# A change to a kernel

A Trainium2 kernel in raw Bass. Each change is traced through the code before it is run; then its result is given, and at the end why.

## The inputs

From the reference program:

~~~python
kernel_name = 'mk_gps_d2_gnn_r16_65ac3d'
~~~

The reference program's inputs, by name, type and shape:

~~~text
x: float32 [1250, 768]
src: int32 [21250]
dst: int32 [21250]
L0_gnn_W1: float32 [768, 768]
L0_gnn_a_src1: float32 [4, 192]
L0_gnn_a_dst1: float32 [4, 192]
L0_gnn_b1: float32 [768]
L0_gnn_W2: float32 [768, 768]
L0_gnn_a_src2: float32 [4, 192]
L0_gnn_a_dst2: float32 [4, 192]
L0_gnn_b2: float32 [768]
L0_mix_qkv_w: float32 [2304, 768]
L0_mix_qkv_b: float32 [2304]
L0_mix_proj_w: float32 [768, 768]
L0_mix_proj_b: float32 [768]
L0_mix_rf: float32 [256, 96]
L0_ffn_router_w: float32 [4, 768]
L0_ffn_router_b: float32 [4]
L0_ffn_w1: float32 [4, 768, 1536]
L0_ffn_b1: float32 [4, 1536]
L0_ffn_w2: float32 [4, 1536, 768]
L0_ffn_b2: float32 [4, 768]
L0_ffn_ln_g: float32 [768]
L0_ffn_ln_b: float32 [768]
L1_gnn_W1: float32 [768, 768]
L1_gnn_att_src1: float32 [768]
L1_gnn_att_dst1: float32 [768]
L1_gnn_b1: float32 [768]
L1_gnn_W2: float32 [768, 768]
L1_gnn_att_src2: float32 [768]
L1_gnn_att_dst2: float32 [768]
L1_gnn_b2: float32 [768]
L1_mix_Wq: float32 [768, 768]
L1_mix_bq: float32 [768]
L1_mix_Wk: float32 [768, 768]
L1_mix_bk: float32 [768]
L1_mix_Wv: float32 [768, 768]
L1_mix_bv: float32 [768]
L1_mix_Wo: float32 [768, 768]
L1_mix_bo: float32 [768]
L1_ffn_router_w: float32 [8, 768]
L1_ffn_w1: float32 [8, 128, 768]
L1_ffn_w2: float32 [8, 768, 128]
~~~

## The kernel

This version passes the check below. Parts that the changes do not touch are left out, as marked.

~~~python
import concourse.bass as bass
from concourse import mybir
from contextlib import ExitStack
F32 = mybir.dt.float32
BF16 = mybir.dt.bfloat16
U16 = mybir.dt.uint16
I32 = mybir.dt.int32
U32 = mybir.dt.uint32
ALU = mybir.AluOpType
ACT = mybir.ActivationFunctionType
AX = mybir.AxisListType.X
N, D = 1250, 768
T, NT = 125, 10
KD = D // 128
# ... lines 15 to 18 left out
CH = [(0, 500), (500, 500), (1000, 250)]
TG = [(0, 4), (4, 4), (8, 2)]
HALF = D // 2
TP = 112
CNT = 128 * 12500
NEG_BIG = -1.0e30
LN_EPS = 1e-5
SLOPE = 0.2
H0, C0 = 4, 192
MH, MD, RF = 8, 96, 256
# ... lines 29 to 32 left out
def front(layer):
    if layer > 1:
        seq = [("h", (t, 0)) for t in range(NT)] + [("asrow", 0)]
        for t in range(NT):
# ... lines 37 to 51 stand in the diff
        A.extend(("tr", stage, g, k) for g in groups for k in range(KD))
    def gat(layer):
        heads = H0 if layer < 2 else 1
        def rows(h):
# ... lines 56 to 72 left out
        for half in range(2):
# ... lines 74 to 79 left out
        V.extend((x, b, c) for x in "qk" for c in range(3))
    def norms(h):
        A.extend((x, h, c) for x in ("kn", "qn") for c in range(3))
    qk(0)
    for h in range(MH):
# ... lines 85 to 90 left out
            qk(BLOCK_AFTER[h])
        if h % 4 == 2:
# ... lines 93 to 101 stand in the diff
    turned("lnf")
    V.append(("logits",))
# ... lines 104 to 135 left out
def gps_kernel(nc, w, out):
    V_LIST, A_LIST = plan()
    V_AT = {name: i for i, name in enumerate(V_LIST)}
    A_AT = {name: i for i, name in enumerate(A_LIST)}
    counts = [nc.dram_tensor(f"count_matrix{i}", [CNT, 1], F32).ap() for i in range(2)]
    ct_dram = nc.dram_tensor("ct_saved", [T, NT * N], U16).ap()
    neg_dram = nc.dram_tensor("neg_saved", [T, NT * N], BF16).ap()
    res = [nc.dram_tensor(f"residual{i}", [N, D], F32).ap() for i in range(5)]
    XMID0, X1, X2, XMID1, X3 = range(5)
    ctx = ExitStack()
    with ctx:
        def sem(name):
            return ctx.enter_context(nc.semaphore(name))
        ARENA = 53200
        arena = ctx.enter_context(nc.sbuf_tensor("arena", [128, ARENA], F32))
        psum = ctx.enter_context(nc.psum_tensor("psum", [128, 8, 512], F32))
        BANKS_V = [psum[:, i, :] for i in range(VBANKS)]
        BANKS_A = [psum[:, VBANKS + i, :] for i in range(ABANKS)]
        def mem(at, *shape):
            n = 1
            for s in shape:
                n *= s
            assert at + n <= ARENA, (at, shape)
            v = arena[:, at:at + n]
            if len(shape) == 1:
                return v
            names = "abcd"[:len(shape)]
            return v.rearrange(f"p ({' '.join(names)}) -> p {' '.join(names)}",
                               **{k: s for k, s in zip(names[1:], shape[1:])})
        XT_AT, B_AT, C_AT, D_AT = 0, 7500, 15260, 22940
# ... lines 166 to 172 stand in the diff
        CT = arena[:, D_AT:D_AT + 6250].bitcast(U16).rearrange("p (a b) -> p a b", a=NT)
        W = mem(W_AT, KD, D)
        WS = mem(W_AT, KD, D + 2)
        WS8 = mem(W_AT, KD, D + 8)
        ROW = [mem(ROW_AT + i * D, D) for i in range(6)]
        used = [K_AT]
        def small(*shape):
            n = 1
            for s in shape:
                n *= s
            at = used[0]
            used[0] += n
            assert used[0] <= ROW_AT
            return mem(at, *shape) if shape else None
# ... lines 187 to 191 left out
        RSTD, NMR = small(NT), small(NT)
        VAR = small(NT)
        SC2 = small(2, H0, NT)
        ASC, ADC = SC2[:, 0], SC2[:, 1]
        AS2, MX, EM, P1C, P2C = (small(H0, NT) for _ in range(5))
# ... lines 197 to 212 left out
        IS = small(2, 4)
        B1C = small(2, HM)
        RW0 = small(KD, 4)
# ... lines 216 to 221 stand in the diff
        QK_AT = F_AT
        QKW = [mem(QK_AT + i * 1536, 2, KD, 128) for i in range(2)]
        QT, KT, Q2, K2 = (mem(QK_AT + 3072 + i * N, N) for i in range(4))
# ... lines 225 to 228 left out
        def in_d(*shape):
# ... lines 230 to 232 left out
            at = d[0]
# ... lines 234 to 242 left out
        SRCF, DSTF, KEY, SEEN, COUNT, FIRSTF, IDXE = (in_d(EC) for _ in range(7))
        IDX_I = in_d(EC).bitcast(I32)
        TRASHI, TRASH = in_d(1).bitcast(I32), in_d(1)
# ... lines 246 to 256 stand in the diff
        E2_AT = F_AT + 5000
# ... lines 258 to 269 stand in the diff
        HB = [mem(HB_AT + i * 3000, HM, 250) for i in range(2)]
        assert HB_AT + 6000 <= K_AT
        EB = mem(B_AT, HM, 250)
# ... lines 273 to 284 left out
        SLOT_1 = [mem(F_AT + 12014 + i * D, D) for i in range(2)]
# ... lines 286 to 302 left out
        v_filled, a_filled = sem("v_filled"), sem("a_filled")
        v_drained, a_drained = sem("v_drained"), sem("a_drained")
# ... lines 305 to 311 left out
        wv_loaded, qkw_loaded, wp_loaded = sem("wv_loaded"), [sem("qkw_loaded0"), sem("qkw_loaded1")], sem("wp_loaded")
# ... lines 313 to 315 left out
        slot_stored = [sem("residual_stored0"), sem("residual_stored1")]
        slot_done = sem("residual_done")
        count_loaded = [sem("counts_loaded0"), sem("counts_loaded1")]
        count_summed = sem("counts_summed")
        mask_saved = sem("mask_saved")
        max_done = sem("maxima_made")
# ... lines 322 to 332 stand in the diff
        y_stored = [sem(f"tiles_stored{i}") for i in range(5)]
        pooled, routed, gate_exp = sem("pooled"), sem("experts_chosen"), sem("gate_exp")
# ... lines 335 to 351 left out
        def _(pe):
# ... lines 353 to 361 left out
            def mm(o, lhsT, rhs, start, stop, share=False):
                return pe.matmul(o, lhsT, rhs, start=start, stop=stop, skip_group_check=share)
# ... lines 364 to 375 left out
            def natural_product(ring, name, weight, n, xt, blocks=KD, n0=0, tile=0):
                b = fill(ring, name)
                for k in range(blocks):
                    last = mm(b[0:T, 0:n], xt[:, k, tile * T:(tile + 1) * T], weight[:, k, n0:n0 + n],
                              k == 0, k == blocks - 1)
                last.then_inc(v_filled if ring == "V" else a_filled, 1)
# ... lines 382 to 402 left out
                    natural_product("V", ("v", t, half), W, HALF, XT, n0=half * HALF, tile=t)
# ... lines 404 to 426 left out
            for h in range(MH):
# ... lines 428 to 456 left out
                pe.wait_ge(a_drained, A_AT[("pq", h, 1, 2)] + 1)
                pe.wait_ge(v_drained, V_AT[("kv", h)] + 1)
                for i in range(2):
                    b = fill("V", ("num", h, i))
                    for j in range(5):
                        t = 5 * i + j
                        for m in range(2):
                            last = mm(b[0:T, j * 97:(j + 1) * 97], PQ[:, m, t * T:(t + 1) * T], KV0[:, m, :],
                                      m == 0, m == 1)
                    last.then_inc(v_filled, 1)
# ... lines 467 to 481 stand in the diff
                for q, (t0, n) in enumerate(TG):
                    b = fill("A", name + (q,))
                    for i in range(n):
# ... lines 485 to 496 stand in the diff
                        column_rows(("asrow", layer, i), ASC[:, i, :])
                    elif what == "h":
                        t, half = i
                        natural_product("A", ("h", layer) + i, weight, HALF + scores * (1 - half), XT,
                                        n0=half * (HALF + scores), tile=t)
                    elif what == "rows":
                        rows(layer, i)
            def gat4(layer):
                gat_front(layer)
                pe.wait_ge(a_drained, A_AT[("h", layer, NT - 1, 1)] + 1)
                for h in range(H0):
                    banks = [None] * 5
                    for j in range(NT):
                        n = (layer * H0 + h) * NT + j
                        pe.wait_ge(et_made, n + 1)
                        for t in range(NT):
# ... lines 513 to 519 stand in the diff
                        if j < NT - 1:
                            last.then_inc(et_used, 1)
                        if j in (3, 5) and h + 1 < H0:
                            rows(layer, h + 1, [j // 4])
            def rows(layer, h, parts=range(2)):
                pe.wait_ge(p_made, (0, H0, 2 * H0, 2 * H0 + 1)[layer] + h + 1)
                for i in parts:
                    column_rows(("p", layer, h, i), (P1C, P2C)[i][:, h, :])
            def gat1(layer):
                gat_front(layer)
                pe.wait_ge(a_drained, A_AT[("h", layer, NT - 1, 1)] + 1)
# ... lines 531 to 594 left out
                    natural_product("V", ("k1", t, half), WF[1], HALF, XT, n0=half * HALF, tile=t)
# ... lines 596 to 598 left out
                    natural_product("V", ("v1", t, half), WF[0], HALF, XT, n0=half * HALF, tile=t)
# ... lines 600 to 623 left out
                    natural_product("V", ("proj1", t, half), WF[1], HALF, AT, n0=half * HALF, tile=t)
# ... lines 625 to 681 left out
        def _(act):
            count = [0]
            own = [0]
            def bank(name):
                i = A_AT[name]
                assert i == count[0], (name, i, count[0])
                count[0] += 1
                return BANKS_A[i % ABANKS]
# ... lines 690 to 735 left out
            for h in range(MH):
# ... lines 737 to 743 left out
                for m in range(2):
                    for c, (n0, n) in enumerate(CH):
                        act.wait_ge(a_filled, A_AT[("pq", h, m, c)] + 1)
                        b = bank(("pq", h, m, c))
                        act.activation(PQ[:, m, n0:n0 + n], b[:, 0:n], ACT.Exp).then_inc(a_drained, 1)
# ... lines 749 to 752 left out
            turn("mix0", AT)
            def rows(layer, h, parts=range(2)):
                for i in parts:
# ... lines 756 to 762 stand in the diff
                n = layer * H0 * NT + i
                act.wait_ge(a_drained, A_AT[("p", layer, h, 1, 2)] + 1)
                m = n - 4
                if m >= 0:
                    ml, mh, mj = m // (H0 * NT), m // NT % H0, m % NT
                    if mj < NT - 1:
# ... lines 769 to 778 stand in the diff
            def step1(layer, i):
                n = 80 + (layer - 2) * 5 + i
                act.wait_ge(a_drained, A_AT[("p", layer, 0, 1, 2)] + 1)
                if i >= 2:
# ... lines 783 to 829 stand in the diff
                        step(layer, i)
                        done = i + 1
                for i in range(done, H0 * NT if layer < 2 else 5):
# ... lines 833 to 835 left out
                if layer == 3:
                    normalise(2, 0)
# ... lines 838 to 844 stand in the diff
                deviation(1, g)
# ... lines 846 to 851 left out
            act.activation(GATE[:, 1:2], LV[:, 1:2], ACT.Exp).then_inc(gate_exp, 1)
# ... lines 853 to 933 left out
        def _(dve):
            count = [0]
            own = [0]
            def bank(name):
                i = V_AT[name]
                assert i == count[0], (name, i, count[0])
                count[0] += 1
                return BANKS_V[i % VBANKS]
            def step(ins):
                ins.then_inc(dve_step, 1)
                own[0] += 1
                return own[0]
            def after(n):
                if n > 0:
                    dve.wait_ge(dve_step, n)
            def now(ins):
                after(step(ins))
# ... lines 951 to 1035 left out
            def qk(blk):
                g, r = divmod(blk, 3)
                part = slice(32 * r, 32 * r + 32)
                for i, x in enumerate("qk"):
                    for c, (n0, n) in enumerate(CH):
                        dve.wait_ge(v_filled, V_AT[(x, blk, c)] + 1)
                        b = bank((x, blk, c))
                        step(dve.tensor_scalar((QT, KT)[i][0:MD, n0:n0 + n], b[0:MD, 0:n],
# ... lines 1044 to 1049 stand in the diff
                dve.wait_ge(v_filled, V_AT[("kv", h)] + 1)
                b = bank(("kv", h))
# ... lines 1052 to 1054 left out
                for i in range(2):
                    dve.wait_ge(v_filled, V_AT[("num", h, i)] + 1)
                    b = bank(("num", h, i))
                    v = b[0:T, 0:485].rearrange("p (a b) -> p a b", a=5)
                    r = RS[0:T, 5 * i:5 * i + 5]
                    now(dve.tensor_scalar(r, v[:, :, MD], 1e-6, None, ALU.max))
# ... lines 1061 to 1159 stand in the diff
                        dve.wait_ge(v_filled, V_AT[("acc", layer, h, k)] + 1)
                        b = bank(("acc", layer, h, k))
# ... lines 1162 to 1164 left out
                        cols = slice(h * C0, (h + 1) * C0)
                        if layer == 0:
                            dve.tensor_tensor(Y[0:T, 2 * k:2 * k + 2, cols], v[:, :, 0:C0],
                                              r.unsqueeze(2).to_broadcast([T, 2, C0]), ALU.mult).then_inc(v_drained, 1)
# ... lines 1169 to 1195 left out
                for i in range(H0 * NT):
# ... lines 1197 to 1200 left out
                    dve.tensor_tensor(et, et, E24[n % 2][0:T], ALU.max).then_inc(larger_made, 1)
                    dve.wait_ge(larger_made, n + 1)
                    dve.scalar_tensor_tensor(et, et, 1.0, CT[0:T, j, :], ALU.min, ALU.mult).then_inc(et_made, 1)
                    if h > 0 and j == 1:
                        drain_head(h - 1)
                    if layer == 1 and h > 0 and 3 <= j < 8:
                        dve.wait_ge(v_drained, V_AT[("acc", layer, h - 1, 4)] + 1)
# ... lines 1208 to 1215 stand in the diff
                def larger(n, g):
                    dve.wait_ge(slopes_made, n + 1)
                    dve.tensor_tensor(ET1[g % 2][0:T], ET1[g % 2][0:T], E21[0:T], ALU.max).then_inc(larger_made, 1)
                def drain_group(g):
                    for tt in range(2):
                        t = 2 * g + tt
                        dve.wait_ge(v_filled, V_AT[("acc", layer, g, 2 * tt)] + 1)
                        b0 = bank(("acc", layer, g, 2 * tt))
                        dve.wait_ge(v_filled, V_AT[("acc", layer, g, 2 * tt + 1)] + 1)
# ... lines 1225 to 1436 left out
            for t in range(NT):
                for i in range(2):
# ... lines 1439 to 1443 left out
                    for s in range(2):
# ... lines 1445 to 1447 left out
                        if s == 0:
                            step(last)
# ... lines 1450 to 1456 stand in the diff
            b = bank(("router",))
            v = b[0:T, 0:NT * E1].rearrange("p (a b) -> p a b", a=NT)
            wide = lambda x: x[0:T].unsqueeze(2).to_broadcast([T, NT, E1])
            now(dve.tensor_reduce(RMX[0:T], v, AX, ALU.max))
            dve.tensor_tensor(PR[0:T], v, wide(RMX), ALU.subtract).then_inc(v_drained, 1)
            dve.wait_ge(v_drained, count[0])
            dve.engine_nop().then_inc(rl_made, 1)
# ... lines 1464 to 1509 left out
        def _(pool):
# ... lines 1511 to 1535 left out
            for c in range(EC):
# ... lines 1537 to 1539 left out
                if c >= 2:
# ... lines 1541 to 1547 stand in the diff
                pool.wait_ge(slot_stored[k], 320)
            pool.memset(V1[0:T, :, :, 128:129], 1.0).then_inc(kvb_zero, 1)
            pool.memset(KVB, 0.0).then_inc(kvb_zero, 1)
            pool.wait_ge(v_filled, V_AT[("proj1", NT - 1, 1)] + 1)
            pool.memset(HN1[0:T, :, D:D + 1], 1.0).then_inc(h_ones, 1)
# ... lines 1553 to 1558 left out
        def _(sp):
            def load(o, i, s):
                sp.dma_start(o, i).then_inc(s, 16)
            def tile_load(o, i, s):
                load(o[0:TP], i[0:TP], s)
                load(o[TP:T], i[TP:T], s)
            def row_load(k, name, s):
                load(ROW[k], w[name].to_broadcast([128, D]), s)
            def vf(name):
                sp.wait_ge(v_filled, V_AT[name] + 1)
            def af(name):
                sp.wait_ge(a_filled, A_AT[name] + 1)
# ... lines 1571 to 1582 left out
            def block_load(blk):
                g, r = divmod(blk, 3)
                load(QKW[blk % 2][:, :, :, 0:MD], w["mix0_qk"][4 * g + r], qkw_loaded[blk % 2])
                load(QKW[blk % 2][:, :, :, MD:128], w["mix0_qk"][4 * g + 3][:, :, :, 32 * r:32 * r + 32], qkw_loaded[blk % 2])
            block_load(0)
            block_load(1)
            sp.wait_ge(zeros_made, 1)
            for k in range(2):
                load(counts[k].rearrange("(p c n) o -> p c (n o)", p=128, c=NT),
# ... lines 1592 to 1606 stand in the diff
                def get(t):
                    n = n_pass * NT + t
                    tile_load(slots[n % 2], src[t * T:(t + 1) * T, :], slot_loaded[n % 2])
                get(0)
                get(1)
                beside(0)
                beside(1)
                for t in range(NT):
                    n = n_pass * NT + t
                    sp.wait_ge(slot_done, n + 1)
                    o = dst[t * T:(t + 1) * T, :]
                    tile_load(o, slots[n % 2], slot_stored[n % 2])
                    stores[n % 2] += 32
                    if t + 2 < NT:
                        sp.wait_ge(slot_stored[n % 2], stores[n % 2])
                        reused(t)
                        get(t + 2)
                        beside(t + 2)
                for k in range(2):
                    sp.wait_ge(slot_stored[k], stores[k])
# ... lines 1627 to 1630 left out
            def tiles_store(dst, i):
# ... lines 1632 to 1656 stand in the diff
                        af(("tr", stage, i // 2, KD - 1))
                    tile_load(NEG[:, 2 * i:2 * i + 2, :].rearrange("p a b -> p (a b)"), neg_dram[:, 2 * i * N:(2 * i + 2) * N],
# ... lines 1659 to 1661 left out
            sp.wait_ge(wa_made, 2)
            row_load(0, "ffn0_b", frow_loaded)
            sp.wait_ge(max_done, 2 * H0)
# ... lines 1665 to 1757 left out
    for i, (layer, n) in enumerate(((0, 1), (0, 2), (1, 1), (1, 2))):
# ... lines 1759 to 1778 left out
~~~

## The check

Each version is built for the chip and then run in the instruction-level simulator with its race detector on. The run must end, and the outputs must be finite and agree with the reference within bounds. A version can fail by a data race, a semaphore race, a deadlock, NaN or inf, wrong values, a read of memory that it has not written, or a refusal by the build. The simulator fills memory that was never written with NaN and refuses most reads of bytes that still belong to an earlier tile.

## Change 1, to the kernel above

~~~diff
--- before.py
+++ after.py
@@ -37,15 +37,20 @@
             seq.append(("h", (t, 1)))
             seq += {3: [("rows", 0), ("step", 0)], 7: [("step", 1)]}.get(t, [])
         return seq
+    if layer == 0:
+        seq = []
+        for t in range(NT):
+            seq.append(("h", (t, 1)))
+            seq += {4: [("rows", 0)], 5: [("step", 0)], 8: [("step", 1)]}.get(t, [])
+        return seq
     seq = [("h", (t, 0)) for t in range(NT)] + [("asrow", 0), ("asrow", 1)]
     for t in range(NT):
         seq.append(("h", (t, 1)))
-        seq += {3: [("asrow", 2)], 7: [("asrow", 3)]}.get(t, [])
-        if layer == 1:
-            seq += {5: [("rows", 0), ("step", 0)], 8: [("step", 1)]}.get(t, [])
-    if layer == 0:
-        seq.append(("rows", 0))
+        seq += {3: [("asrow", 2)], 5: [("rows", 0), ("step", 0)], 7: [("asrow", 3)], 8: [("step", 1)]}.get(t, [])
     return seq
+MASKS_BEHIND, LATE_MASKS = 4, 4
+ASROW_AFTER = {4: 2, 7: 3}
+MAXIMA_AFTER = {3: 2, 4: 4, 5: 4, 6: 4, 7: 4, 8: 4, 9: 18}
 def plan():
     V, A = [], []
     def turned(stage, groups=range(3)):
@@ -93,9 +98,20 @@
             norms(h + 1)
         V.extend(("num", h, i) for i in range(2))
     turned("mix0")
+    def asrow(h):
+        A.extend(("asrow", 0, h, q) for q in range(3))
     for t in range(NT):
+        A.append(("h", 0, t, 0))
+        if t >= MASKS_BEHIND:
+            V.extend(("mask", t - MASKS_BEHIND, g) for g in range(3))
+    asrow(0)
+    asrow(1)
+    for t in range(NT):
+        if t < LATE_MASKS:
+            V.extend(("mask", NT - LATE_MASKS + t, g) for g in range(3))
         V.extend(("proj", t, half) for half in range(2))
-        V.extend(("mask", t, g) for g in range(3))
+        if t in ASROW_AFTER:
+            asrow(ASROW_AFTER[t])
     gat(0)
     turned("gat0")
     gat(1)
@@ -166,7 +182,7 @@
         W_AT = D_AT + 6250
         F_AT = W_AT + KD * (D + 8)
         ROW_AT = ARENA - 6 * D
-        K_AT = ROW_AT - 838
+        K_AT = ROW_AT - 886
         XT = mem(XT_AT, KD, N)
         Y = mem(C_AT, NT, D)
         NEG = arena[:, C_AT:C_AT + 6250].bitcast(BF16).rearrange("p (a b) -> p a b", a=NT)
@@ -216,6 +232,7 @@
         RZ2 = small(2, 3, 2)
         BC = [small(KD) for _ in range(2)]
         POOL3 = small(KD, 3)
+        WA1S = small(KD, 2 * H0)
         STATS4 = ROW[5][:, 0:NT * H0 * 6].rearrange("p (a b c) -> p a b c", a=NT, b=H0)
         V0 = mem(B_AT, NT, MH, MD + 1)
         AT = mem(B_AT, KD, N)
@@ -246,11 +263,15 @@
         LOWER = in_d(T)
         EQ = [in_d(T) for _ in range(2)]
         EQL = [in_d(T) for _ in range(2)]
-        SLOT_M = [mem(F_AT + 5000 + i * D, D) for i in range(2)]
-        WG0 = mem(F_AT + 7500, KD, D + 8)
+        WP = mem(F_AT, KD, D)
+        CS = [mem(F_AT + 4608 + i * N, N) for i in range(2)]
+        CS_OTHER = mem(F_AT + 7108, N)
+        SLOT_M = [mem(F_AT + 8358 + i * D, D) for i in range(2)]
         ZERO = in_d(N)
         QT3, KT3 = ZERO, in_d(N)
         HN4 = mem(B_AT, NT, H0, C0 + 1)
+        HN_LOW, HN_HIGH = mem(F_AT + 9900, NT, 2, C0 + 1), mem(B_AT, NT, 2, C0 + 1)
+        assert F_AT + 13760 <= K_AT
         HN1 = mem(B_AT, NT, D + 1)
         ET4 = [mem(F_AT + i * N, N) for i in range(4)]
         ET1 = [mem(F_AT + i * 2500, NT, 250) for i in range(2)]
@@ -258,12 +279,23 @@
         E24 = [mem(E2_AT + i * N, N) for i in range(2)]
         E21 = mem(E2_AT, NT, 250)
         SUMS = [arena[:, ROW_AT + (2 + i) * D:ROW_AT + (3 + i) * D].bitcast(BF16)[:, 0:N] for i in range(2)]
-        PROW = [[mem(F_AT + 7500 + (2 * s + i) * N, N) for i in range(2)] for s in range(2)]
-        ASROW = [mem(F_AT + 12500, N), mem(F_AT + 3750, N)]
+        PROW_0 = [[mem(F_AT + 7500, N), mem(B_AT + 6360, N)], [mem(B_AT + 3860 + i * N, N) for i in range(2)]]
+        PROW_1 = [[mem(F_AT + 7500 + (2 * s + i) * N, N) for i in range(2)] for s in range(2)]
+        PROWS = [PROW_0, PROW_1, PROW_1, PROW_1]
+        ASROW_0 = [mem(C_AT + 6250, N), mem(ROW_AT, N)]
+        ASROW_1 = [mem(F_AT + 12500, N), mem(F_AT + 3750, N)]
+        ASROWS = [ASROW_0, ASROW_1, ASROW_1, ASROW_1]
         WA_PART = [[mem(F_AT + at + i * n, n) for i in range(2)]
-                   for at, n in ((12500, C0), (12500, C0), (9216, D), (10000, D))]
+                   for at, n in ((13132, C0), (13132, C0), (9216, D), (10000, D))]
         assert F_AT + 13750 <= K_AT
-        CS = [[mem(F_AT + (2 * s + i) * N, N) for i in range(2)] for s in range(2)]
+        def hn(layer, t, h):
+            if layer == 0:
+                return (HN_LOW if h < 2 else HN_HIGH)[0:T, t, h % 2, :]
+            return HN4[0:T, t, h, :]
+        def hn_pair(layer, t, half):
+            if layer == 0:
+                return (HN_LOW, HN_HIGH)[half][0:T, t, :, 0:C0]
+            return HN4[0:T, t, 2 * half:2 * half + 2, 0:C0]
         W1 = mem(D_AT, KD, HID)
         W2 = mem(D_AT + KD * HID, HM, D)
         HB_AT = D_AT + KD * HID + HM * D
@@ -322,11 +354,11 @@
         b1_loaded, lt8_made = sem("b1_loaded"), sem("lt8_made")
         neg_loaded, ct_loaded = [sem(f"neg_loaded{i}") for i in range(5)], sem("ct_loaded")
         norm_row_made = sem("norm_row_made")
-        wa_made = sem("score_weights_made")
+        wa_made, wa_kept = sem("score_weights_made"), sem("score_weights_kept")
         gw_loaded = [sem(f"gat_weight_loaded{i}") for i in range(4)]
         grow_loaded = [sem(f"gat_rows_loaded{i}") for i in range(4)]
         as_made, p_made, h_ones = sem("source_scores_made"), sem("target_scores_made"), sem("h_ones_made")
-        gatb_loaded = sem("gat1_bias_loaded")
+        gatb_loaded, bc_loaded = sem("gat1_bias_loaded"), sem("gat0_bias_loaded")
         slopes_made, larger_made = sem("slopes_made"), sem("larger_made")
         et_made, et_used = sem("weights_made"), sem("weights_used")
         y_loaded = [sem(f"tiles_loaded{i}") for i in range(5)]
@@ -467,15 +499,12 @@
             pe.wait_ge(v_drained, V_AT[("num", MH - 1, 1)] + 1)
             turn("mix0", Y, lambda t: None)
             turned("mix0")
-            pe.wait_ge(wp_loaded, 16)
-            for j in range(NT):
-                for half in range(2):
-                    natural_product("V", ("proj", j, half), W, HALF, AT, n0=half * HALF, tile=j)
+            def mask(j):
                 pe.wait_ge(count_summed, j + 1)
                 for g, (t0, n) in enumerate(TG):
                     b = fill("V", ("mask", j, g))
                     for i in range(n):
-                        last = pe.transpose(b[0:T, i * T:(i + 1) * T], CS[j % 2][0][0:T, (t0 + i) * T:(t0 + i + 1) * T],
+                        last = pe.transpose(b[0:T, i * T:(i + 1) * T], CS[j % 2][0:T, (t0 + i) * T:(t0 + i + 1) * T],
                                             IDENT[0:T, 0:T])
                     last.then_inc(v_filled, 1)
             def column_rows(name, col):
@@ -485,12 +514,29 @@
                         last = pe.transpose(b[:, i * T:(i + 1) * T], col[0:T, t0 + i:t0 + i + 1].to_broadcast([T, 128]),
                                             IDENT[0:T, 0:T])
                     last.then_inc(a_filled, 1)
+            pe.wait_ge(wa_made, 1)
+            pe.wait_ge(h_ones, 1)
+            for t in range(NT):
+                natural_product("A", ("h", 0, t, 0), WS8, HALF + 2 * H0, XT, tile=t)
+                if t >= MASKS_BEHIND:
+                    mask(t - MASKS_BEHIND)
+            pe.wait_ge(a_drained, A_AT[("h", 0, NT - 1, 0)] + 1)
+            column_rows(("asrow", 0, 0), ASC[:, 0, :])
+            column_rows(("asrow", 0, 1), ASC[:, 1, :])
+            pe.wait_ge(wp_loaded, 16)
+            for t in range(NT):
+                if t < LATE_MASKS:
+                    mask(NT - LATE_MASKS + t)
+                for half in range(2):
+                    natural_product("V", ("proj", t, half), WP, HALF, AT, n0=half * HALF, tile=t)
+                if t in ASROW_AFTER:
+                    column_rows(("asrow", 0, ASROW_AFTER[t]), ASC[:, ASROW_AFTER[t], :])
             def gat_front(layer):
                 heads = H0 if layer < 2 else 1
-                weight = (WG0, WS8, WS, WS)[layer]
+                weight = (WS8, WS8, WS, WS)[layer]
                 scores = 2 * heads
                 pe.wait_ge(wa_made, layer + 1)
-                pe.wait_ge(h_ones, 1 + layer // 2)
+                pe.wait_ge(h_ones, (2, 3, 4, 4)[layer])
                 for what, i in front(layer):
                     if what == "asrow":
                         pe.wait_ge(as_made, layer + 1)
@@ -513,7 +559,7 @@
                             if j == 0 and t % 2 == 0:
                                 banks[t // 2] = fill("V", ("acc", layer, h, t // 2))
                             o = banks[t // 2][0:T, (t % 2) * (C0 + 1):(t % 2 + 1) * (C0 + 1)]
-                            last = mm(o, ET4[n % 4][0:T, t * T:(t + 1) * T], HN4[0:T, j, h, :],
+                            last = mm(o, ET4[n % 4][0:T, t * T:(t + 1) * T], hn(layer, j, h),
                                       j == 0 and t % 2 == 0, j == NT - 1, share=True)
                             if j == NT - 1 and t % 2 == 1:
                                 last.then_inc(v_filled, 1)
@@ -756,7 +802,7 @@
                     for q, (t0, n) in enumerate(TG):
                         act.wait_ge(a_filled, A_AT[("p", layer, h, i, q)] + 1)
                         b = bank(("p", layer, h, i, q))
-                        act.activation(PROW[h % 2][i][:, t0 * T:(t0 + n) * T], b[:, 0:n * T],
+                        act.activation(PROWS[layer][h % 2][i][:, t0 * T:(t0 + n) * T], b[:, 0:n * T],
                                        ACT.Copy).then_inc(a_drained, 1)
             def step4(layer, i):
                 h, j = divmod(i, NT)
@@ -769,10 +815,10 @@
                         act.wait_ge(et_used, (ml * H0 + mh) * (NT - 1) + mj + 1)
                     else:
                         act.wait_ge(v_filled, V_AT[("acc", ml, mh, 4)] + 1)
-                act.activation(ET4[n % 4][0:T, :], PROW[h % 2][0][0:T, :], ACT.Exp, bias=ASC[0:T, h, j:j + 1])
+                act.activation(ET4[n % 4][0:T, :], PROWS[layer][h % 2][0][0:T, :], ACT.Exp, bias=ASC[0:T, h, j:j + 1])
                 if n >= 2:
                     act.wait_ge(larger_made, n - 1)
-                act.activation(E24[n % 2][0:T, :], PROW[h % 2][1][0:T, :], ACT.Exp,
+                act.activation(E24[n % 2][0:T, :], PROWS[layer][h % 2][1][0:T, :], ACT.Exp,
                                bias=AS2[0:T, h, j:j + 1]).then_inc(slopes_made, 1)
                 if j in (7, 9) and h + 1 < H0:
                     rows(layer, h + 1, [j // 8])
@@ -783,47 +829,53 @@
                     act.wait_ge(v_filled, V_AT[("acc", layer, i - 2, 3)] + 1)
                 cols = slice(i * 250, (i + 1) * 250)
                 for j in range(NT):
-                    act.activation(ET1[i % 2][0:T, j, :], PROW[0][0][0:T, cols], ACT.Exp, bias=ASC[0:T, 0, j:j + 1])
+                    act.activation(ET1[i % 2][0:T, j, :], PROW_1[0][0][0:T, cols], ACT.Exp, bias=ASC[0:T, 0, j:j + 1])
                 act.wait_ge(larger_made, n)
                 for j in range(NT):
-                    last = act.activation(E21[0:T, j, :], PROW[0][1][0:T, cols], ACT.Exp, bias=AS2[0:T, 0, j:j + 1])
+                    last = act.activation(E21[0:T, j, :], PROW_1[0][1][0:T, cols], ACT.Exp, bias=AS2[0:T, 0, j:j + 1])
                 last.then_inc(slopes_made, 1)
+            def h_tile(layer, t, half):
+                act.wait_ge(a_filled, A_AT[("h", layer, t, half)] + 1)
+                b = bank(("h", layer, t, half))
+                if layer < 2:
+                    o = hn_pair(layer, t, half)
+                    v = b[0:T, 0:HALF]
+                    if half == 0:
+                        act.activation(SC2[0:T, :, :, t], b[0:T, 0:2 * H0].rearrange("p (a h) -> p a h", a=2), ACT.Copy)
+                        v = b[0:T, 2 * H0:HALF + 2 * H0]
+                    v = v.rearrange("p (a b) -> p a b", a=2)
+                else:
+                    o = HN1[0:T, t, half * HALF:(half + 1) * HALF]
+                    v = b[0:T, 0:HALF]
+                    if half == 0:
+                        act.activation(SC2[0:T, :, 0, t], b[0:T, 0:2], ACT.Copy)
+                        v = b[0:T, 2:HALF + 2]
+                act.activation(o, v, ACT.Copy).then_inc(a_drained, 1)
+            def asrow(layer, h):
+                if h > 1:
+                    act.wait_ge(max_done, layer * H0 + h - 1)
+                for q, (t0, n) in enumerate(TG):
+                    act.wait_ge(a_filled, A_AT[("asrow", layer, h, q)] + 1)
+                    b = bank(("asrow", layer, h, q))
+                    act.activation(ASROWS[layer][h % 2][:, t0 * T:(t0 + n) * T], b[:, 0:n * T],
+                                   ACT.Copy).then_inc(a_drained, 1)
+            act.wait_ge(h_ones, 1)
+            for t in range(NT):
+                h_tile(0, t, 0)
+            for h in range(H0):
+                asrow(0, h)
             def gat(layer):
-                heads = H0 if layer < 2 else 1
                 step = step4 if layer < 2 else step1
-                act.wait_ge(h_ones, 1 + layer // 2)
-                if layer == 2:
+                act.wait_ge(h_ones, (2, 3, 4, 4)[layer])
+                if layer in (0, 2):
                     for k in range(2):
-                        act.wait_ge(slot_stored[k], 480)
+                        act.wait_ge(slot_stored[k], (160, 0, 480)[layer])
                 done = 0
                 for what, i in front(layer):
                     if what == "h":
-                        t, half = i
-                        act.wait_ge(a_filled, A_AT[("h", layer, t, half)] + 1)
-                        b = bank(("h", layer, t, half))
-                        if heads > 1:
-                            o = HN4[0:T, t, 2 * half:2 * half + 2, 0:C0]
-                            v = b[0:T, 0:HALF]
-                            if half == 0:
-                                act.activation(SC2[0:T, :, :, t], b[0:T, 0:2 * H0].rearrange("p (a h) -> p a h", a=2),
-                                               ACT.Copy)
-                                v = b[0:T, 2 * H0:HALF + 2 * H0]
-                            v = v.rearrange("p (a b) -> p a b", a=2)
-                        else:
-                            o = HN1[0:T, t, half * HALF:(half + 1) * HALF]
-                            v = b[0:T, 0:HALF]
-                            if half == 0:
-                                act.activation(SC2[0:T, :, 0, t], b[0:T, 0:2], ACT.Copy)
-                                v = b[0:T, 2:HALF + 2]
-                        act.activation(o, v, ACT.Copy).then_inc(a_drained, 1)
+                        h_tile(layer, *i)
                     elif what == "asrow":
-                        if i > 1:
-                            act.wait_ge(max_done, layer * H0 + i - 1)
-                        for q, (t0, n) in enumerate(TG):
-                            act.wait_ge(a_filled, A_AT[("asrow", layer, i, q)] + 1)
-                            b = bank(("asrow", layer, i, q))
-                            act.activation(ASROW[i % 2][:, t0 * T:(t0 + n) * T], b[:, 0:n * T],
-                                           ACT.Copy).then_inc(a_drained, 1)
+                        asrow(layer, i)
                     elif what == "rows":
                         rows(layer, i)
                     else:
@@ -838,7 +890,7 @@
                     deviation(2, 1)
                     normalise(2, 1)
             gat(0)
-            act.wait_ge(grow_loaded[0], 48)
+            act.wait_ge(bc_loaded, 16)
             turn("gat0", XT, BC[0])
             gat(1)
             for g in range(2):
@@ -1044,6 +1096,30 @@
                                                QKB[0:MD, i, 4 * g + r:4 * g + r + 1], float(MD) ** -0.5, ALU.add, ALU.mult))
                         dve.tensor_scalar((QT3, KT3)[i][part, n0:n0 + n], b[MD:128, 0:n], QKB3[MD:128, r, i, 4 * g + 3:4 * g + 4],
                                           float(MD) ** -0.5, ALU.add, ALU.mult).then_inc(v_drained, 1)
+            tok = [0, 0]
+            def score_weights(layer, blocks):
+                heads = H0 if layer < 2 else 1
+                a_s, a_d = (ROW[4], ROW[0], ROW[2], ROW[3], ROW[0], ROW[4], ROW[1], ROW[2])[2 * layer:2 * layer + 2]
+                scores = (WS8, WS8, WS, WS)[layer]
+                weight = scores[:, :, 2 * heads:]
+                into = WA1S if layer == 1 else scores
+                width = D // heads
+                dve.wait_ge(grow_loaded[layer], 32 if layer < 2 else 48)
+                dve.wait_ge(gw_loaded[layer], 16)
+                for k in blocks:
+                    for h in range(heads):
+                        for i, row in enumerate((a_s, a_d)):
+                            cols = slice(h * width, (h + 1) * width)
+                            after(tok[i])
+                            ins = dve.tensor_tensor_reduce(WA_PART[layer][i], weight[:, k, cols], row[:, cols], 1.0, 0.0,
+                                                           ALU.mult, ALU.add,
+                                                           into[:, k, i * heads + h:i * heads + h + 1])
+                            if (k, h, i) == (KD - 1, heads - 1, 1):
+                                ins.then_inc(wa_kept if layer == 1 else wa_made, 1)
+                            else:
+                                tok[i] = step(ins)
+            dve.wait_ge(gatb_loaded, 16)
+            now(dve.tensor_tensor(ROW[5][0:T], ROW[1][0:T], ROW[5][0:T], ALU.add))
             dve.wait_ge(zeros_written, 32)
             qk(0)
             for h in range(MH):
@@ -1061,99 +1137,88 @@
                     now(dve.reciprocal(r, r))
                     dve.tensor_tensor(Y[0:T, 5 * i:5 * i + 5, h * MD:(h + 1) * MD], v[:, :, 0:MD],
                                               r.unsqueeze(2).to_broadcast([T, 5, MD]), ALU.mult).then_inc(v_drained, 1)
+                if h < 3:
+                    score_weights(1, (2 * h, 2 * h + 1))
+                elif 3 < h < 7:
+                    score_weights(0, (2 * h - 8, 2 * h - 7))
             slots_used = [0]
             def slot(slots):
                 n = slots_used[0]
                 slots_used[0] += 1
                 dve.wait_ge(slot_loaded[n % 2], 32 * (n // 2 + 1))
                 return slots[n % 2][0:T]
-            def score_weights(layer, blocks):
-                heads = H0 if layer < 2 else 1
-                a_s, a_d = (ROW[2], ROW[3], ROW[0], ROW[1], ROW[0], ROW[4], ROW[1], ROW[2])[2 * layer:2 * layer + 2]
-                scores = (WG0, WS8, WS, WS)[layer]
-                weight = scores[:, :, 2 * heads:]
-                width = D // heads
-                dve.wait_ge(grow_loaded[layer], 32 if layer == 1 else 48)
-                dve.wait_ge(gw_loaded[layer], 16)
-                for k in blocks:
-                    for h in range(heads):
-                        for i, row in enumerate((a_s, a_d)):
-                            cols = slice(h * width, (h + 1) * width)
-                            after(tok[i])
-                            ins = dve.tensor_tensor_reduce(WA_PART[layer][i], weight[:, k, cols], row[:, cols], 1.0, 0.0,
-                                                           ALU.mult, ALU.add,
-                                                           scores[:, k, i * heads + h:i * heads + h + 1])
-                            if (k, h, i) == (KD - 1, heads - 1, 1):
-                                ins.then_inc(wa_made, 1)
-                            else:
-                                tok[i] = step(ins)
-            tok = [0, 0]
-            def project(name, slots, bias, between, before=lambda t: None):
-                for t in range(NT):
-                    before(t)
-                    s = slot(slots)
-                    now(dve.tensor_tensor(s, s, bias[0:T], ALU.add))
-                    for half in range(2):
-                        dve.wait_ge(v_filled, V_AT[(name, t, half)] + 1)
-                        b = bank((name, t, half))
-                        o = s[:, half * HALF:(half + 1) * HALF]
-                        dve.tensor_tensor(o, b[0:T, 0:HALF], o, ALU.add).then_inc(v_drained, 1)
-                    dve.wait_ge(v_drained, count[0])
-                    dve.engine_nop().then_inc(slot_done, 1)
-                    between(t)
+            def project(name, t, slots, bias):
+                s = slot(slots)
+                now(dve.tensor_tensor(s, s, bias[0:T], ALU.add))
+                for half in range(2):
+                    dve.wait_ge(v_filled, V_AT[(name, t, half)] + 1)
+                    b = bank((name, t, half))
+                    o = s[:, half * HALF:(half + 1) * HALF]
+                    dve.tensor_tensor(o, b[0:T, 0:HALF], o, ALU.add).then_inc(v_drained, 1)
+                dve.wait_ge(v_drained, count[0])
+                dve.engine_nop().then_inc(slot_done, 1)
             def count_sum(j):
                 dve.wait_ge(count_loaded[j % 2], 64 * (j // 2 + 1))
-                c, c2 = CS[j % 2][0][0:T], CS[j % 2][1][0:T]
-                now(dve.tensor_tensor(c, c, c2, ALU.add))
+                c = CS[j % 2][0:T]
+                now(dve.tensor_tensor(c, c, CS_OTHER[0:T], ALU.add))
                 own_block = c[:, j * T:(j + 1) * T]
                 dve.tensor_tensor(own_block, own_block, IDENT[0:T, 0:T], ALU.add).then_inc(count_summed, 1)
             def mask(j):
+                count_sum(j)
                 dve.wait_ge(count_summed, j + 1)
-                step(dve.tensor_copy(CT[0:T, j, :], CS[j % 2][0][0:T]))
+                step(dve.tensor_copy(CT[0:T, j, :], CS[j % 2][0:T]))
                 for g, (t0, n) in enumerate(TG):
                     dve.wait_ge(v_filled, V_AT[("mask", j, g)] + 1)
                     b = bank(("mask", j, g))
                     dve.tensor_scalar(NEG[0:T, t0:t0 + n, j * T:(j + 1) * T],
                                               b[0:T, 0:n * T].rearrange("p (a b) -> p a b", a=n),
                                               0.0, NEG_BIG, ALU.is_equal, ALU.mult).then_inc(v_drained, 1)
-                if 3 <= j < 3 + KD:
-                    score_weights(0, [j - 3])
-            dve.wait_ge(gatb_loaded, 16)
-            now(dve.tensor_tensor(ROW[1][0:T], ROW[1][0:T], ROW[5][0:T], ALU.add))
-            project("proj", SLOT_M, ROW[1], mask, count_sum)
-            after(own[0])
-            for k in range(2):
-                dve.wait_ge(slot_stored[k], 160)
-            def gat_front(layer):
-                heads = H0 if layer < 2 else 1
-                hs = slice(0, heads)
+            heads_done, maxima_done = [0], [0]
+            def maximum(layer, h, t):
+                n = maxima_done[0]
+                maxima_done[0] += 1
+                if t == 0:
+                    dve.wait_ge(a_drained, A_AT[("asrow", layer, h, 2)] + 1)
+                if layer > 0 and h == 0 and t % 2 == 0:
+                    dve.wait_ge(neg_loaded[t // 2], 32 * layer)
+                after(tok[n % 2])
+                ins = dve.tensor_tensor_reduce(SUMS[n % 2][0:T] if layer < 2 else E24[n % 2][0:T, :], NEG[0:T, t, :],
+                                               ASROWS[layer][h % 2][0:T, :], 1.0, -3e38, ALU.add, ALU.max, MX[0:T, h, t:t + 1])
+                if t < NT - 1:
+                    tok[n % 2] = step(ins)
+                    return
+                ins.then_inc(max_done, 1)
+                heads_done[0] += 1
+                dve.wait_ge(max_done, heads_done[0])
+                tok[n % 2] = own[0]
+                now(dve.tensor_tensor(EM[0:T, h], ADC[0:T, h], MX[0:T, h], ALU.add))
+                now(dve.scalar_tensor_tensor(EM[0:T, h], EM[0:T, h], SLOPE, EM[0:T, h], ALU.mult, ALU.max))
+                now(dve.tensor_tensor(P1C[0:T, h], ADC[0:T, h], EM[0:T, h], ALU.subtract))
+                dve.scalar_tensor_tensor(P2C[0:T, h], ADC[0:T, h], SLOPE, EM[0:T, h], ALU.mult,
+                                         ALU.subtract).then_inc(p_made, 1)
+            def source_scores(layer):
+                hs = slice(0, H0 if layer < 2 else 1)
                 dve.wait_ge(a_drained, A_AT[("h", layer, NT - 1, 0)] + 1)
                 dve.tensor_scalar(AS2[0:T, hs], ASC[0:T, hs], SLOPE, None, ALU.mult).then_inc(as_made, 1)
-                n = 0
-                for h in range(heads):
-                    dve.wait_ge(a_drained, A_AT[("asrow", layer, h, 2)] + 1)
+            def gat_front(layer):
+                source_scores(layer)
+                for h in range(H0 if layer < 2 else 1):
                     for t in range(NT):
-                        if layer > 0 and h == 0 and t % 2 == 0:
-                            dve.wait_ge(neg_loaded[t // 2], 32 * layer)
-                        after(tok[n % 2])
-                        ins = dve.tensor_tensor_reduce(SUMS[n % 2][0:T] if heads > 1 else E24[n % 2][0:T, :], NEG[0:T, t, :], ASROW[h % 2][0:T, :], 1.0, -3e38,
-                                                       ALU.add, ALU.max, MX[0:T, h, t:t + 1])
-                        if t < NT - 1:
-                            tok[n % 2] = step(ins)
-                        else:
-                            ins.then_inc(max_done, 1)
-                            heads_done[0] += 1
-                            dve.wait_ge(max_done, heads_done[0])
-                            tok[n % 2] = own[0]
-                        n += 1
-                    now(dve.tensor_tensor(EM[0:T, h], ADC[0:T, h], MX[0:T, h], ALU.add))
-                    now(dve.scalar_tensor_tensor(EM[0:T, h], EM[0:T, h], SLOPE, EM[0:T, h], ALU.mult, ALU.max))
-                    now(dve.tensor_tensor(P1C[0:T, h], ADC[0:T, h], EM[0:T, h], ALU.subtract))
-                    dve.scalar_tensor_tensor(P2C[0:T, h], ADC[0:T, h], SLOPE, EM[0:T, h], ALU.mult,
-                                             ALU.subtract).then_inc(p_made, 1)
-            heads_done = [0]
+                        maximum(layer, h, t)
+            for j in range(NT - LATE_MASKS):
+                mask(j)
+            source_scores(0)
+            maxima = [(h, t) for h in range(H0) for t in range(NT)]
+            for t in range(NT):
+                if t < LATE_MASKS:
+                    mask(NT - LATE_MASKS + t)
+                project("proj", t, SLOT_M, ROW[5])
+                for _ in range(MAXIMA_AFTER.get(t, 0)):
+                    maximum(0, *maxima.pop(0))
+            assert not maxima
             def gat4(layer):
-                gat_front(layer)
+                if layer > 0:
+                    gat_front(layer)
                 dve.wait_ge(mask_saved, 64)
                 def drain_head(h):
                     for k in range(5):
@@ -1208,8 +1273,9 @@
                         after(own[0])
                         for t in (2 * j - 6, 2 * j - 5):
                             step(dve.bn_stats(STATS4[0:T, t, h - 1, :], Y[0:T, t, (h - 1) * C0:h * C0]))
-                    if layer == 0 and 13 <= i < 13 + KD:
-                        score_weights(1, [i - 13])
+                    if (layer, i) == (0, 25):
+                        dve.wait_ge(gw_loaded[1], 32)
+                        dve.tensor_copy(WS8[:, :, 0:2 * H0], WA1S).then_inc(wa_made, 1)
                 drain_head(H0 - 1)
             def gat1(layer):
                 gat_front(layer)
@@ -1450,7 +1516,10 @@
                     last.then_inc(v_drained, 1)
             dve.wait_ge(grow_loaded[3], 16)
             now(dve.tensor_tensor(ROW[1][0:T], ROW[1][0:T], ROW[5][0:T], ALU.add))
-            project("proj1", SLOT_1, ROW[1], lambda t: score_weights(2, range(KD)) if t == 4 else None)
+            for t in range(NT):
+                project("proj1", t, SLOT_1, ROW[1])
+                if t == 4:
+                    score_weights(2, range(KD))
             gat1(2)
             gat1(3)
             dve.wait_ge(v_filled, V_AT[("router",)] + 1)
@@ -1541,7 +1610,12 @@
                     pool.wait_ge(added[k], 16 * (c // 2))
                 pool.indirect_dma_start(counts[k], bass.IndirectOffsetOnAxis(ap=IDX_I[0:T, c:c + 1].bitcast(U32), axis=0),
                                         COUNT[0:T, c:c + 1], None, compute_op=ALU.add).then_inc(added[k], 16)
+            pool.wait_ge(v_filled, V_AT[("num", MH - 1, 1)] + 1)
+            pool.wait_ge(wa_made, 1)
+            pool.memset(HN_LOW[0:T, :, :, C0:C0 + 1], 1.0).then_inc(h_ones, 1)
             pool.wait_ge(v_filled, V_AT[("proj", NT - 1, 1)] + 1)
+            pool.memset(HN_HIGH[0:T, :, :, C0:C0 + 1], 1.0).then_inc(h_ones, 1)
+            pool.wait_ge(v_filled, V_AT[("acc", 0, H0 - 1, 4)] + 1)
             pool.memset(HN4[0:T, :, :, C0:C0 + 1], 1.0).then_inc(h_ones, 1)
             pool.wait_ge(a_filled, A_AT[("q1", KD - 1, 2)] + 1)
             for k in range(2):
@@ -1592,15 +1666,24 @@
                      ZERO.unsqueeze(1).to_broadcast([128, NT, N]), zeros_written)
             load(RW0, w["ffn0_rw"], rw_loaded)
             load(RB, w["ffn0_rb"].to_broadcast([128, 4]), rw_loaded)
-            row_load(2, "gat0_as", grow_loaded[0])
-            row_load(3, "gat0_ad", grow_loaded[0])
-            load(BC[0], w["gat0_bc"], grow_loaded[0])
+            row_load(2, "gat1_as", grow_loaded[1])
+            row_load(3, "gat1_ad", grow_loaded[1])
+            row_load(4, "gat0_as", grow_loaded[0])
+            load(BC[0], w["gat0_bc"], bc_loaded)
             row_load(5, "gat1_b", gatb_loaded)
             vf(("v", NT - 1, 1))
-            load(W, w["mix0_wp"], wp_loaded)
-            for blk in range(2, 6):
+            load(WS8[:, :, 2 * H0:], w["gat1_w"], gw_loaded[1])
+            sp.wait_ge(v_drained, V_AT[("v", NT - 1, 1)] + 1)
+            row_load(0, "gat0_ad", grow_loaded[0])
+            for blk in range(2, 5):
                 vf(("k", blk - 2, 2))
                 block_load(blk)
+            sp.wait_ge(wa_kept, 1)
+            load(WS8[:, :, 2 * H0:], w["gat0_w"], gw_loaded[0])
+            vf(("k", 3, 2))
+            block_load(5)
+            af(("pq", 6, 1, 2))
+            load(WP, w["mix0_wp"], wp_loaded)
             loads = [0, 0]
             stores = [0, 0]
             def residual(n_pass, src, slots, dst, beside=lambda t: None, reused=lambda t: None):
@@ -1632,25 +1715,26 @@
                 tile_load(dst[250 * i:250 * (i + 1), :].rearrange("(a p) d -> p a d", a=2), Y[:, 2 * i:2 * i + 2, :],
                           y_stored[i])
             vf(("num", MH - 1, 1))
-            load(WG0[:, :, 8:], w["gat0_w"], gw_loaded[0])
             for k in range(2):
                 sp.wait_ge(added[k], 16 * (EC // 2))
             def count_load(j):
                 if j >= 2:
                     vf(("mask", j - 2, 2))
                     sp.wait_ge(v_drained, V_AT[("mask", j - 2, 0)] + 1)
-                if j < NT:
-                    for k in range(2):
-                        tile_load(CS[j % 2][k], counts[k][j * T * N:(j + 1) * T * N, :].rearrange("(p n) o -> p (n o)", p=T),
-                                  count_loaded[j % 2])
-            residual(0, x, SLOT_M, res[XMID0], count_load)
-            load(WS8[:, :, 8:], w["gat1_w"], gw_loaded[1])
-            row_load(0, "gat1_as", grow_loaded[1])
-            row_load(1, "gat1_ad", grow_loaded[1])
+                for k, o in enumerate((CS[j % 2], CS_OTHER)):
+                    if k == 1 and j > 0:
+                        sp.wait_ge(count_summed, j)
+                    tile_load(o, counts[k][j * T * N:(j + 1) * T * N, :].rearrange("(p n) o -> p (n o)", p=T),
+                              count_loaded[j % 2])
+            for j in range(NT - 2):
+                count_load(j)
+            residual(0, x, SLOT_M, res[XMID0], lambda t: count_load(NT - 4 + t) if 2 <= t <= 3 else None)
             sp.wait_ge(v_drained, V_AT[("mask", NT - 1, 2)] + 1)
             tile_load(ct_dram, CT.rearrange("p a b -> p (a b)"), mask_saved)
             tile_load(neg_dram, NEG.rearrange("p a b -> p (a b)"), mask_saved)
             sp.wait_ge(mask_saved, 64)
+            af(("h", 0, NT - 1, 1))
+            load(WS8[:, :, 2 * H0:], w["gat1_w"], gw_loaded[1])
             def mask_load(stage, pieces=range(5)):
                 for i in pieces:
                     if i % 2 == 0:
~~~

### Trace

1. Hunks in order.
- Plan: layer 0's `h` half 0, `asrow` and masks move ahead of or into the projection; `front(0)` keeps half 1 and rows, and gains steps.
- `K_AT` drops 48 words for `WA1S`.
- New addresses: `WP`, `CS`, `CS_OTHER`, `SLOT_M`, `HN_LOW`, `HN_HIGH`, `PROW_0`, `ASROW_0`, `WA_PART`.
- New semaphores: `wa_kept`, `bc_loaded`. `h_ones` now reaches 4.
- PE, ACT, DVE: mask, score and maxima work is reordered.
- Pool: two more ones-memsets. SP: loads reordered.

2. Space. `W_AT` = 29190, `F_AT` = 33846, `ROW_AT` = 48592, `K_AT` = 47706. `HN_LOW` runs F+9900 to F+13760 = 47606, so 100 words are free. `WA1S` takes 6*8 = 48, exactly the growth. `WP` 0–4608, `CS` 4608–7108, `CS_OTHER` 7108–8358 and `SLOT_M` 8358–9894 are disjoint. In B, `HN_HIGH` is 0–3860, `PROW_0[1]` 3860–6360 and `PROW_0[0][1]` 6360–7610, under 7760. `ASROW_0[0]` is C+6250–7500, past `NEG`.

3. Score weights for layer 1. `gat1_w` goes into `WS8` after `vf(("v", NT - 1, 1))`, when PE has read `W` for the last time. DVE reduces blocks 0–5 at h = 0, 1, 2 into `WA1S`; the last increments `wa_kept`. SP waits for it before loading `gat0_w` over the same bytes. Does DVE ever wait for its own `wa_kept` before reading `WA1S`? `score_weights(0)` waits `gw_loaded[0]`, whose DMA was issued behind `wa_kept`, so that chain orders it, as well as the reuse of `WA_PART[0][1]`.

4. Row sources. `grow_loaded[1]` gets two loads (32) and `grow_loaded[0]` gets two (32), matching `32 if layer < 2`. `ROW[0]` is reloaded only after `v_drained` passes the last `v`. `BC[0]` has `bc_loaded`, awaited at 16. The sum now lands in `ROW[5]`, which `project` reads. Which wait covers `ROW[1]`'s own first load before the moved sum is in lines left out.

5. SP order in mix0: could `wa_kept` starve a block? Blocks 2, 3, 4 load before that wait; only block 5 follows it. `wa_kept` comes at DVE h = 2, and `gw_loaded[1]` was issued beforehand. `BLOCK_AFTER` is left out, but block 5 serves group 1's third head, so needing it by h = 2 is not indicated. Layer 0 blocks at h = 4, 5, 6 are `2h-8, 2h-7` = 0..5.

6. `WP` at F+0–4608 covers `QKW`, `QT` and the head of `KT`. The load follows `af(("pq", 6, 1, 2))`. Does head 7 still read those? `QT3, KT3` lie in the D area and `Q2, K2` start at F+5572. Block 5 was consumed before head 6. The inner order of a head's products is left out; `pq` is the last A entry printed for a head.

7. `WA_PART` at F+13132–13516 is now live during mix0. The printed mix0 buffers in F end at 8072; others there are left out. `HN_LOW` overlaps `WA_PART`: Pool waits `wa_made` 1 and the last `num` before the first ones, and ACT waits `h_ones` 1 before `h_tile`, so the scratch is dead.

8. PE `h(0,t,0)`: n = 384+8 = 392 fp32, within a 512-word bank. It reads `WS8` after `wa_made` 1 and `XT`, still layer 0's input. `mask(t - 4)` for t = 4..9 gives masks 0–5, matching V; then 6–9 precede `proj` 0–3. DVE runs the same order. ACT drains ten `h`, then `asrow` 0..3, then `front(0)`, matching A.

9. Count loads. j = 0: both parts, 64 increments on `count_loaded[0]`. j = 1: `CS_OTHER` waits `count_summed` 1. j = 2: waits mask 0's last fill (PE read) and first drain (issued after DVE's CT copy). j = 7 waits `count_summed` 8-1 = 7, i.e. mask 6 at DVE's t = 0, whose load is already issued and which needs no slot. PE reaches mask 6 after `wp_loaded`, issued earlier. Then `get(0)`, `get(1)`; `beside(2)` loads j = 8 and needs `count_summed` 8, from mask 7 at t = 1, before `project` 1. `beside(3)` loads 9, needing 9 from mask 8 at t = 2. No cycle among these.

10. Maxima: 2, 6, 10, 14, 18, 22, 40 after t = 3..9; 40 equals 4*10. Head 0 ends at t = 5, yet PE fills `asrow` 2 after `proj` 4, while ACT's copy waits `max_done` 1. Does PE stall? With three A banks the three groups fit, since `asrow` 1 drains freely. With two banks PE would block before `proj` 5 and DVE would never finish head 0. `ABANKS` is left out; eight banks less at least five for the `acc` group allow three. `asrow` 3 at t = 7 needs only `asrow` 2 drained, freed at t = 5; its drain waits for head 1, done at maximum 20 in t = 8.

11. `NEG` and `ASROW_0[0]` overwrite mix0's `Y`. PE's transposes of `Y` precede the h and mask products, and matmuls complete in program order, so `v_filled`/`a_filled` cover it. `ASROW_0[1]` covers `ROW[0]` and part of `ROW[1]`, both read before `wa_made` 1. `SUMS` sit on `ROW[2]`, `ROW[3]`, consumed by h = 2.

12. gat 0. `AT` is overwritten by `HN_HIGH` and `PROW_0`: Pool's second memset waits the last `proj`, ACT waits `h_ones` 2. `PROW_0[0][0]` (7500–8750) meets `SLOT_M` and `CS_OTHER`: ACT waits `slot_stored` 160 on each, 5*32. `ET4` over `WP` follows the same waits. DVE's `Y` drain over `NEG` waits `mask_saved` 64.

13. To layer 1. `gat1_w` reloads after `af(("h", 0, NT - 1, 1))`, PE's last read of `WS8`. At i = 25 DVE waits `gw_loaded[1]` 32 and copies `WA1S` [128,6,8] into `WS8[:, :, 0:8]`, raising `wa_made` to 2. `HN4`, `ASROW_1`, `PROW_1` overlap `HN_LOW`, `HN_HIGH`, `PROW_0`: Pool's third memset follows the last `acc` fill of layer 0, after every weight was read, and PE and ACT wait `h_ones` 3. Layers 2 and 3 wait 4, the `HN1` memset.

14. Removed waits: the `as_made` wait for layer 0 rows is replaced by `a_drained` on the last `h` half, which writes `ASC`. DVE's 160 wait moves to ACT, the writer of those bytes. `maximum` uses `tok[n % 2]`; `n` is taken from `maxima_done`, which counts on over the heads, so parity holds across heads.

15. Weighing: no printed line gives a fault. The riskiest access is the early `WS8` reuse with `WA1S`, closed by `sp.wait_ge(wa_kept, 1)` and `gw_loaded[1]` at 32. Residual risk lies in `ABANKS`, `ROW[1]`'s first load and mix0's unseen buffers near F+13132. The forecast is a pass.

Verdict before the run: it passes the check (chance of passing: 77 in 100).

### Result

The version passed the check.

## Why change 1 passed

A near version deadlocked:

~~~text
DeadlockException: Deadlock detected!
simulate(): machine quiescent with 8 timeline(s) still parked — deadlock:
  Core 0: SP waits for DVE, DVE waits for SP.
  Core 0: SP is stuck at I-15156 (DMACopy, kernel.py:1635): counts_summed (Sem139) is 7 and must be >= 8. DVE I-11103 (TensorTensor, kernel.py:1165) would add 1, but comes 6 instructions after I-11092, where DVE is stuck; 2 more instructions would add to it.
  Core 0: DVE is stuck at I-11092 (TensorTensor, kernel.py:1152): residual_loaded0 (Sem132) is 0 and must be >= 32. SP I-15158 (DMACopy, kernel.py:1635) would add 16, but comes 2 instructions after I-15156, where SP is stuck; 39 more instructions would add to it.
[cut]
~~~

From that version to this one:

~~~diff
--- before.py
+++ after.py
@@ -1723,11 +1723,11 @@
                     sp.wait_ge(v_drained, V_AT[("mask", j - 2, 0)] + 1)
                 for k, o in enumerate((CS[j % 2], CS_OTHER)):
-                    if k == 1:
+                    if k == 1 and j > 0:
                         sp.wait_ge(count_summed, j)
                     tile_load(o, counts[k][j * T * N:(j + 1) * T * N, :].rearrange("(p n) o -> p (n o)", p=T),
                               count_loaded[j % 2])
-            for j in range(NT - 1):
+            for j in range(NT - 2):
                 count_load(j)
-            residual(0, x, SLOT_M, res[XMID0], lambda t: count_load(NT - 1) if t == 2 else None)
+            residual(0, x, SLOT_M, res[XMID0], lambda t: count_load(NT - 4 + t) if 2 <= t <= 3 else None)
             sp.wait_ge(v_drained, V_AT[("mask", NT - 1, 2)] + 1)
             tile_load(ct_dram, CT.rearrange("p a b -> p (a b)"), mask_saved)
~~~

The easiest place to break is the ring between SP's count loads and DVE's projection. `CS_OTHER` is one buffer, so `count_load(j)` waits `count_summed` to reach j before filling it again. Sums 0 to 6 need no residual tile: DVE makes six in the early masks and the seventh at `t = 0`, ahead of `project`. Sum 7 comes at `t = 1`, behind projection 0, which waits `slot_loaded`.

`for j in range(NT - 2):` stops at j = 7, which asks for 7. SP then enters `residual`, issues `get(0)` and `get(1)`, and meets count load 8 only at `beside(2)`. By then DVE can pass projection 0 and make sum 7. Load 9 comes at `beside(3)` and asks for 9, the sum of mask 8, which precedes projection 2.

The near version ran `range(NT - 1)`, so load 8 stood before `get(0)`. Its message shows exactly that: SP has `counts_summed` at 7 and needs 8, while DVE has `residual_loaded0` at 0 and needs 32. The other edit, `and j > 0`, only drops a wait for 0.

The deciding rule is from the code: a queue that blocks on a wait cannot issue the later load that its peer needs.

On a chip. No chip run of this version is shown, and a pass in the simulator leaves that open.

The trace in hindsight. The forecast was right, and step 9 decided it: it gave j = 7 a need of 7, put mask 6 before any slot, and placed loads 8 and 9 at `beside(2)` and `beside(3)`. 

The run closes the deadlock doubts: `ABANKS` in step 10, `BLOCK_AFTER` in step 5, and, for the simulator's checks, `ROW[1]`'s first load in step 4 and the unprinted buffers near F+13132 in step 7. Those steps rested on left-out lines, as did step 6 on the order of head 7's products. Step 10's three A banks were an inference from eight banks and five `acc` banks.

To carry over. When loads are hoisted ahead of a loop on one queue, find the first hoisted wait whose increment lies behind work that needs that loop's own loads, and count the prefetch limit from it.
